# A change to a kernel

A Trainium2 kernel in raw Bass. Each change is traced through the code before it is run; then its result is given, and at the end why.

## The inputs

From the reference program:

~~~python
kernel_name = 'mk_macaron_d1_jaxref_r8_2dbc9f'
~~~

The reference program's inputs, by name, type and shape:

~~~text
L0_attn_q: float32 [2, 512, 512]
L0_attn_w_qkv: float32 [6144, 512]
L0_attn_w_dense: float32 [512, 4096]
L0_ffn_gate_w: float32 [16, 512]
L0_ffn_w_gate_up: float32 [16, 256, 512]
L0_ffn_w_down: float32 [16, 512, 128]
L0_ffn_shared_w_gate_up: float32 [1024, 512]
L0_ffn_shared_w_down: float32 [512, 512]
~~~

## The kernel

This version passes the check below. Parts that the changes do not touch are left out, as marked.

~~~python
from contextlib import ExitStack
from collections import namedtuple
import concourse.bass as bass
from concourse import mybir
F32 = mybir.dt.float32
F32R = mybir.dt.float32r
U32 = mybir.dt.uint32
I32 = mybir.dt.int32
ALU = mybir.AluOpType
ACT = mybir.ActivationFunctionType
AX_X = mybir.AxisListType.X
P = 128
BATCH, SEQ, HID = 2, 512, 512
TOK = BATCH * SEQ
TT = TOK // P
HC = HID // P
NEXP, INTER = 16, 128
NSH = 4
HALF = TT // BATCH
SLOTS = NSH * BATCH
BEFORE = 6
# ... lines 22 to 37 left out
def build(nc, x_in, ffn_w, gate_w, wq, wkv, wd, out):
    keep = ExitStack()
    with keep:
# ... lines 41 to 67 left out
        wtop = sb("wtop", [P, TT, 2], F32)
# ... lines 69 to 110 left out
        with ExitStack() as st:
# ... lines 112 to 114 left out
            with ExitStack() as sub:
                yg = sb("yg", [P, TT, 2, HID], F32, sub)
# ... lines 117 to 144 left out
        ffn = [sems(f"ffn{n}", "gu_hi gu_lo dn_hi dn_lo g_mm u_mm silu mul act_hi act_lo d_mm added")
               for n in range(2)]
        moe = [sems(f"moe{n}", "weights x_mm x_out gu_mm silu mul h_mm h_out y_mm y_out added")
               for n in range(2)]
        tile_part = sems("tile_part", "front_hi front_lo front_mm back_hi middle_lo back_lo dn_hi dn_lo x_lo h_lo")
        gathered = [sem(f"gathered{t}") for t in range(TT)]
        tile_in = [sem(f"tile_in{k}") for k in range(RING)]
        tile_out = [sem(f"tile_out{k}") for k in range(RING)]
        att = sems("att", "w_hi w_lo proj_mm proj_hi proj_out s_mm masked exp inv normed t_mm t_hi t_lo "
                          "pv_mm pv_hi pv_lo o_mm added")
        stored = sem("stored")
        def wait(eng, s, value):
            if isinstance(value, int) and value <= 0:
                return
            eng.wait_ge(s, value)
        block = keep.enter_context(nc.Block())
        def norm_bank(n, t):
            if n == 1:
                return t if t < HALF else 2 * (t % 2)
# ... lines 164 to 210 left out
            flat = "p c d -> p (c d)"
            base = 6 + 10 * g
            if k == 4:
                for r in range(G):
                    n = base + 3 + r if exists(8 * g + k, 0, UNITS - 9) else base + 1 + r
                    cut(wds[r][0][:], wds[r][1][:], raw_d[:, r], n)
            if exists(8 * g + k, 0, UNITS - 9):
                if k == 3:
                    cut(wks[0][:].rearrange(flat), wks[1][:].rearrange(flat), raw_kv[:, 0].rearrange(flat), base + 1)
                    cut(wvs[0][:].rearrange(flat), wvs[1][:].rearrange(flat), raw_kv[:, 1].rearrange(flat), base + 2)
                if 4 <= k <= 7:
                    r = k - 4
                    cut(wqs[r][0][:].rearrange(flat), wqs[r][1][:].rearrange(flat), raw_q[:, r].rearrange(flat),
                        base + 7 + r)
        @block.sync
        def _(sp):
            xv = x_in.rearrange("(t p) h -> p t h", p=P)
            for pair_at, s in enumerate((loaded.x0, loaded.x1, loaded.x2, loaded.x3)):
                part = slice(2 * pair_at, 2 * pair_at + 2)
                sp.dma_start(x[:, part, :], xv[:, part, :]).then_inc(s, 16)
            sp.dma_start(gw_raw[:], gate_w).then_inc(loaded.gate, 16)
            def load_shared(n, e):
                f = ffn[n]
                if e >= 2:
                    sp.wait_ge(f.dn_hi, e - 1)
                    sp.wait_ge(f.dn_lo, e - 1)
                sp.dma_start(raw_w[e % 2][:], ffn_w[NEXP + e]).then_inc(raw_loaded[e % 2], 16)
            def load_tile(n, it, k):
                j = 4 * it + k
                wait(sp, moe[n].x_mm, j - RING + 1)
                sp.dma_start(xn[:, k, :], x_rows[bass.ds(j * P, P), :]).then_inc(tile_in[k], 16)
            def store_tile(n, it, k):
                j = 4 * it + k
                sp.wait_ge(moe[n].y_out, j + 1)
                sp.dma_start(y_rows[bass.ds(j * P, P), :], xn[:, RING + k, :]).then_inc(tile_out[k], 16)
            def feed_forward(n):
                if n == 1:
                    sp.wait_ge(att.pv_mm, UNITS)
                for e in range(2):
                    load_shared(n, e)
                if n == 1:
                    sp.wait_ge(att.o_mm, UNITS)
                if n == 0:
                    sp.wait_ge(consts.zero, 1)
                    sp.dma_start(x_rows.rearrange("(j p) h -> p j h", p=P),
                                 experts[:, (NEXP - 1) * FW:(NEXP - 1) * FW + HID].unsqueeze(1).to_broadcast([P, TILES, HID])
                                 ).then_inc(route[n].cleared, 16)
                def load_expert(e):
                    sp.dma_start(experts[:, e * FW:(e + 1) * FW], ffn_w[e]).then_inc(moe[n].weights, 16)
                for e in range(NEXP // 2):
                    if e == 4:
                        load_shared(n, 2)
                    load_expert(e)
                load_shared(n, 3)
                sp.wait_ge(moe[n].weights, LOADED_HALF)
                if n == 0:
                    sp.wait_ge(route[n].cleared, 16)
                for e in range(NEXP // 2, NEXP // 2 + EARLY[n]):
                    load_expert(e)
                sp.wait_ge(route[n].scattered, 2 * TT * 16)
                for k in range(4):
                    load_tile(n, 0, k)
                left = list(range(NEXP // 2 + EARLY[n], NEXP))
                for it in (1, 2):
                    for k in range(4):
                        load_tile(n, it, k)
                        for e in left[:4 if it == 1 and k == 0 else 1]:
                            load_expert(left.pop(0))
                        store_tile(n, it - 1, k)
                with sp.Fori(3, TILES // 4) as it:
                    for k in range(4):
                        load_tile(n, it, k)
                        store_tile(n, it - 1, k)
                last = TILES // 4
                for k in range(4):
                    if k < TILES % 4:
                        load_tile(n, last, k)
                    store_tile(n, last - 1, k)
                for k in range(TILES % 4):
                    store_tile(n, last, k)
# ... lines 291 to 296 stand in the diff
                wait(sp, att.w_hi, 6 + 10 * (g - 1))
                wait(sp, att.w_lo, 6 + 10 * (g - 1))
                sp.dma_start(raw_kv[:], wkv[bass.ds(g, 1)].rearrange("a p k c d -> (a p) k c d")).then_inc(loaded.kv, 16)
                sp.dma_start(raw_q[:], wq[bass.ds(g, 1)].rearrange("a p r c d -> (a p) r c d")).then_inc(loaded.q, 16)
                wait(sp, att.w_hi, 6 + 10 * (g - 1) + 6)
                wait(sp, att.w_lo, 6 + 10 * (g - 1) + 6)
                sp.dma_start(raw_d[:], wd[bass.ds(g, 1)].rearrange("a p r h -> (a p) r h")).then_inc(loaded.d, 16)
            feed_forward(1)
            for t in range(TT):
                sp.wait_ge(moe[1].added, 4 * (t // 2) + 3 + t % 2)
                sp.dma_start(out[t * P:(t + 1) * P, :], x[:, t, :]).then_inc(stored, 16)
            sp.wait_ge(stored, TT * 16)
        @block.gpsimd
        def _(pool):
            nc.gpsimd.memset(experts[:, (NEXP - 1) * FW:(NEXP - 1) * FW + HID], 0.0).then_inc(consts.zero, 1)
            nc.gpsimd.memset(ident[:], 0.0).then_inc(consts.mem, 1)
            nc.gpsimd.memset(ones[:], 1.0).then_inc(consts.mem, 1)
            nc.gpsimd.memset(below[:], 1.0).then_inc(consts.mem, 1)
            nc.gpsimd.memset(earlier[:], 1.0).then_inc(consts.mem, 1)
            nc.gpsimd.iota(counts_i[:], pattern=[[1, TILES + 3]], base=0, channel_multiplier=0).then_inc(consts.mem, 1)
            pool.wait_ge(consts.mem, 5)
            nc.gpsimd.affine_select(out=ident[:], in_=ident[:], compare_op=ALU.not_equal, fill=1.0, base=0,
                                    pattern=[[-1, P]], channel_multiplier=1).then_inc(consts.ident, 1)
            nc.gpsimd.affine_select(out=below[:], in_=below[:], compare_op=ALU.is_gt, fill=0.0, base=0,
                                    pattern=[[1, P]], channel_multiplier=-1).then_inc(consts.below, 1)
            nc.gpsimd.affine_select(out=earlier[:], in_=earlier[:], compare_op=ALU.is_gt, fill=0.0, base=0,
                                    pattern=[[1, NEXP], [-1, NEXP]], channel_multiplier=0).then_inc(consts.earlier, 1)
            nc.gpsimd.tensor_copy(counts[:], counts_i[:]).then_inc(consts.counts, 1)
            def low_gu(n, e):
                pool.wait_ge(ffn[n].gu_hi, e + 1)
                nc.gpsimd.tensor_tensor(wgu[1][:].rearrange("p c k i -> p (c k i)"), raw_w[e % 2][:, 0:GU],
                                        wgu[0][:].bitcast(F32).rearrange("p c k i -> p (c k i)"),
                                        ALU.subtract).then_inc(ffn[n].gu_lo, 1)
            def low_dn(n, e):
                pool.wait_ge(ffn[n].dn_hi, e + 1)
                nc.gpsimd.tensor_tensor(wdn[1][:], raw_w[e % 2][:, GU:FW], wdn[0][:].bitcast(F32),
                                        ALU.subtract).then_inc(ffn[n].dn_lo, 1)
            def routed(n):
                base = n * TILES
                def back(par, at, count):
                    pool.wait_ge(tile_part.back_hi, base + count)
                    nc.gpsimd.tensor_tensor(tback[par][1][:, FRONT:], experts[:, bass.ds(at + 2 * FRONT, GU - 2 * FRONT)],
                                            tback[par][0][:, FRONT:].bitcast(F32),
                                            ALU.subtract).then_inc(tile_part.back_lo, 1)
                def step(it, k, at, there):
                    j, par = 4 * it + k, k % 2
                    if exists(j, 0, TILES - 2):
                        back(1 - par, at[k + 1], j + 2)
                    if exists(j, 0, TILES - 1):
                        pool.wait_ge(tile_part.dn_hi, base + j + 1)
                        nc.gpsimd.tensor_tensor(tdn[par][1][:], experts[:, bass.ds(at[k] + GU, HID)],
                                                tdn[par][0][:].bitcast(F32),
                                                ALU.subtract).then_inc(tile_part.dn_lo, 1)
                low_gu(n, NSH - 1)
                back(0, places(pool, 0)[0][0], 1)
                low_dn(n, NSH - 1)
                tile_steps(pool, step)
            def feed_forward(n):
                low_gu(n, 0)
                pool.wait_ge(route[n].rows, 1)
                if n == 0:
                    pool.wait_ge(route[n].cleared, 16)
                for t in range(TT):
                    for m in range(2):
                        nc.gpsimd.indirect_dma_start(
                            out=x_rows, out_offset=bass.IndirectOffsetOnAxis(ap=rows[:, t, m:m + 1], axis=0),
                            in_=xn[:, t, :], in_offset=None).then_inc(route[n].scattered, 16)
                routed(n)
                for k in range(RING):
                    pool.wait_ge(tile_out[k], copies(n + 1, k, 0))
                pool.wait_ge(moe[n].y_mm, TILES)
                for t in range(TT):
                    for m in range(2):
                        nc.gpsimd.indirect_dma_start(
                            out=yg[:, t, m, :], out_offset=None, in_=y_rows,
                            in_offset=bass.IndirectOffsetOnAxis(ap=rows[:, t, m:m + 1], axis=0)
                        ).then_inc(gathered[t], 16)
            def slot(g, k):
                u = 8 * g + k
                r = k % 4
                if exists(u, 0, UNITS - 1):
                    for i in (3, 2, 0, 1):
                        if i == 3:
                            wait(pool, att.inv, u + 1)
                        s = sp_[k % 2][:, TRI[i]:TRI[i + 1]]
                        nc.gpsimd.tensor_tensor(s, s, pinv[k % 2][:, i:i + 1].to_broadcast([P, P * (i + 1)]),
                                                ALU.mult).then_inc(att.normed, 1)
                cuts(g, k, low_part)
            def low_part(hi, lo, raw, count):
                wait(pool, att.w_hi, count)
                nc.gpsimd.tensor_tensor(lo, raw, hi.bitcast(F32), ALU.subtract).then_inc(att.w_lo, 1)
            feed_forward(0)
            pool.wait_ge(moe[0].y_mm, TILES)
# ... lines 390 to 397 left out
        def _(act):
            def roots(n, h):
                act.wait_ge(norm[n].var, h + 1)
                part = slice(HALF * h, HALF * h + HALF)
                nc.scalar.activation(root[:, part], rvar[:, part], ACT.Sqrt).then_inc(norm[n].root, 1)
            def turned_norm(n, h):
                for t in range(HALF * h, HALF * h + HALF):
# ... lines 405 to 415 left out
            def cut_gu(n, e):
                f = ffn[n]
                act.wait_ge(raw_loaded[e % 2], 16 * (n * NSH // 2 + e // 2 + 1))
                wait(act, f.u_mm, 2 * e)
                nc.scalar.activation(wgu[0][:].rearrange("p c k i -> p (c k i)"), raw_w[e % 2][:, 0:GU],
                                     ACT.Copy).then_inc(f.gu_hi, 1)
            def cut_dn(n, e):
                f = ffn[n]
                wait(act, f.d_mm, 4 * 2 * e)
                nc.scalar.activation(wdn[0][:], raw_w[e % 2][:, GU:FW], ACT.Copy).then_inc(f.dn_hi, 1)
            def shared(n, first, last):
                f = ffn[n]
                for s in range(first, last):
                    par = s % 2
                    act.wait_ge(f.g_mm, s + 1)
                    wait(act, f.act_lo, s - 1)
                    if s == 1:
                        act.wait_ge(route[n].turned, 1)
                    nc.scalar.activation(sg[par][:], bank[par][:], ACT.Silu).then_inc(f.silu, 1)
                    if s % 2 and s // 2 + 1 < NSH:
                        cut_gu(n, s // 2 + 1)
                    act.wait_ge(f.mul, s + 1)
                    wait(act, f.d_mm, 4 * (s - 1))
                    nc.scalar.activation(ab[par][0][:], sg[par][:], ACT.Copy).then_inc(f.act_hi, 1)
                    if s % 2 == 0 and s and s != BEFORE:
                        cut_dn(n, s // 2)
            def routed(n):
                m = moe[n]
# ... lines 444 to 455 left out
                def step(it, k, at, there):
                    j, par = 4 * it + k, k % 2
                    if exists(j, 0, TILES - 2):
                        wait(act, m.gu_mm, j)
# ... lines 460 to 468 left out
                    if exists(j, 0, TILES - 1):
                        act.wait_ge(m.gu_mm, j + 1)
                        nc.scalar.activation(ht[:], bank[par][:, 0:INTER], ACT.Silu).then_inc(m.silu, 1)
                        if isinstance(j, int) and j == 0:
                            act.wait_ge(ffn[n].dn_lo, NSH)
                        wait(act, m.y_mm, j - 1)
# ... lines 475 to 479 left out
                act.wait_ge(ffn[n].dn_lo, NSH - 1)
                front(at[0])
                turned(0, 1)
                cut_dn(n, BEFORE // 2)
                tile_steps(act, step, loads=True)
            def attention():
                def high_part(hi, lo, raw, count):
                    nc.scalar.activation(hi, raw, ACT.Copy).then_inc(att.w_hi, 1)
                def high_parts(g, k):
# ... lines 489 to 495 left out
                    if k == 4:
                        act.wait_ge(loaded.d, 16 * (g + 1))
                        wait(act, att.o_mm, u - 4)
                    cuts(g, k, high_part)
                def turned_hi(u, n, lo_col, hi_col, b):
                    act.wait_ge(att.t_mm, 3 * u + n + 1)
                    if n == 0:
                        wait(act, att.pv_mm, u)
                    nc.scalar.activation(pT[0][:, lo_col:hi_col], bank[b][:, 0:hi_col - lo_col],
                                         ACT.Copy).then_inc(att.t_hi, 1)
                def slot(g, k):
# ... lines 507 to 522 left out
                    if exists(u, 1, UNITS):
                        ru, bu = (k - 1) % 4, ((k - 1) // 4) % 2
                        act.wait_ge(att.pv_mm, u)
                        wait(act, att.o_mm, u - 1 - ru - 4)
# ... lines 527 to 550 left out
            def feed_forward(n):
# ... lines 552 to 562 left out
                shared(n, 0, 1)
                router(n)
                shared(n, 1, BEFORE)
                routed(n)
                shared(n, BEFORE, SLOTS)
# ... lines 568 to 571 left out
        def _(dve):
            def normalise(n, h):
                s = norm[n]
                part = slice(HALF * h, HALF * h + HALF)
                count = [(2 * HALF + 5) * (n * BATCH + h)]
# ... lines 577 to 580 left out
                if n == 1:
                    dve.wait_ge(moe[0].added, 2 * HALF * (h + 1))
                if n == 2:
                    dve.wait_ge(att.added, UNITS - HALF * (1 - h))
                for t in range(HALF * h, HALF * h + HALF):
# ... lines 586 to 589 left out
                for t in range(HALF * h, HALF * h + HALF):
                    dve.wait_ge(norm_chain, count[0] - HALF + 1 + t % HALF)
                    nc.vector.bn_aggr(mv[:, t, :], stats[:, t, :]).then_inc(norm_chain, 1)
                count[0] += HALF
                dve.wait_ge(norm_chain, count[0])
                then(nc.vector.tensor_scalar(veps[:, part], mv[:, part, 1], EPS, None, ALU.add))
                nc.vector.reciprocal(rvar[:, part], veps[:, part]).then_inc(s.var, 1)
                dve.wait_ge(s.root, h + 1)
                then(nc.vector.tensor_tensor(newt[:, part], root[:, part], root[:, part], ALU.mult))
                then(nc.vector.tensor_tensor(newt[:, part], newt[:, part], veps[:, part], ALU.mult))
                then(nc.vector.tensor_scalar(newt[:, part], newt[:, part], -0.5, 1.5, ALU.mult, ALU.add))
                then(nc.vector.tensor_tensor(rstd[:, part], newt[:, part], root[:, part], ALU.mult))
                for t in range(HALF * h, HALF * h + HALF):
                    nc.vector.tensor_scalar(xn[:, t, :], x[:, t, :], mv[:, t, 0:1], rstd[:, t:t + 1], ALU.subtract,
                                            ALU.mult).then_inc(s.mul, 1)
            def turned_norm(n, h):
                s = norm[n]
                for t in range(HALF * h, HALF * h + HALF):
                    dve.wait_ge(s.hi, t + 1)
                    nc.vector.tensor_tensor(xnT[1][:, :, t * P:(t + 1) * P],
                                            bank[norm_bank(n, t)][:].rearrange("p (c t) -> p c t", c=HC),
                                            xnT[0][:, :, t * P:(t + 1) * P].bitcast(F32),
                                            ALU.subtract).then_inc(s.lo, 1)
            def router(n):
                s = route[n]
                count = [0]
                def then(ins):
                    count[0] += 1
                    ins.then_inc(s.chain, 1)
                    dve.wait_ge(s.chain, count[0])
                logits = bank[7][:, 0:TT * NEXP].rearrange("p (t e) -> p t e", e=NEXP)
                dve.wait_ge(s.turned, 1)
                then(nc.vector.tensor_reduce(lmax[:], logits, AX_X, ALU.max))
                nc.vector.tensor_tensor(lsub[:], logits, lmax[:].unsqueeze(2).to_broadcast([P, TT, NEXP]),
                                        ALU.subtract).then_inc(s.sub, 1)
                dve.wait_ge(s.exp, 1)
                then(nc.vector.tensor_reduce(lsum[:], lexp[:], AX_X, ALU.add))
                then(nc.vector.reciprocal(lrec[:], lsum[:]))
                then(nc.vector.tensor_tensor(prob[:], lexp[:], lrec[:].unsqueeze(2).to_broadcast([P, TT, NEXP]),
                                             ALU.mult))
                for t in range(TT):
                    last = nc.vector.max(top8[:, t, :], prob[:, t, :])
                then(last)
                for t in range(TT):
                    last = nc.vector.max_index(idx8[:, t, :], top8[:, t, :], prob[:, t, :])
                then(last)
                then(nc.vector.tensor_copy(idxf[:], idx8[:]))
                then(nc.vector.tensor_tensor(tsum[:], top8[:, :, 0], top8[:, :, 1], ALU.add))
                then(nc.vector.reciprocal(trec[:], tsum[:]))
                then(nc.vector.tensor_scalar(trec[:], trec[:], 0.5, None, ALU.mult))
                then(nc.vector.tensor_tensor(wtop[:], top8[:, :, 0:2], trec[:].unsqueeze(2).to_broadcast([P, TT, 2]),
                                             ALU.mult))
                dve.wait_ge(consts.counts, 1)
                for m in range(2):
                    then(nc.vector.tensor_tensor(hot[:, m], counts[:, 0:NEXP].unsqueeze(1).to_broadcast([P, TT, NEXP]),
                                                 idxf[:, :, m:m + 1].to_broadcast([P, TT, NEXP]), ALU.is_equal))
                nc.vector.tensor_tensor(chosen[:], hot[:, 0], hot[:, 1], ALU.add).then_inc(s.chosen, 1)
                return then
            def place(n, then):
                s = route[n]
                rank = bank[3][:, 0:TT * NEXP].rearrange("p (t e) -> p t e", e=NEXP)
                total = bank[3][:, TT * NEXP:(TT + 1) * NEXP]
                dve.wait_ge(s.ranked, 1)
                then(nc.vector.tensor_scalar(tsum[:], counts[:, 0:TT], float(P), None, ALU.mult))
                then(nc.vector.tensor_tensor(wide[:, 0:TT, :], total.unsqueeze(1).to_broadcast([P, TT, NEXP]),
                                             tsum[:].unsqueeze(2).to_broadcast([P, TT, NEXP]), ALU.is_gt))
                then(nc.vector.tensor_reduce(ntile[:], wide[:, 0:TT, :].rearrange("p t e -> p e t"), AX_X, ALU.add))
                then(nc.vector.tensor_tensor(wide[:, 0:NEXP, :], earlier[:],
                                             ntile[:].unsqueeze(1).to_broadcast([P, NEXP, NEXP]), ALU.mult))
                then(nc.vector.tensor_reduce(ahead[:], wide[:, 0:NEXP, :], AX_X, ALU.add))
                then(nc.vector.tensor_tensor(upto[:], ahead[:], ntile[:], ALU.add))
                then(nc.vector.tensor_scalar(ahead[:], ahead[:], float(P), None, ALU.mult))
                then(nc.vector.tensor_tensor(spot[:], rank, ahead[:].unsqueeze(1).to_broadcast([P, TT, NEXP]), ALU.add))
                then(nc.vector.tensor_tensor(hot[:], hot[:], spot[:].unsqueeze(1).to_broadcast([P, 2, TT, NEXP]),
                                             ALU.mult))
                then(nc.vector.tensor_reduce(rowf[:], hot[:], AX_X, ALU.add))
                then(nc.vector.tensor_copy(rows[:].rearrange("p t m -> p m t"), rowf[:]))
                then(nc.vector.tensor_tensor(wide[0:1], counts[0:1].unsqueeze(2).to_broadcast([1, TILES + 3, NEXP]),
                                             upto[0:1].unsqueeze(1).to_broadcast([1, TILES + 3, NEXP]), ALU.is_gt))
                then(nc.vector.tensor_reduce(tilef[:], wide[0:1], AX_X, ALU.add))
                then(nc.vector.tensor_scalar(tilef[:], tilef[:], float(NEXP - 1), None, ALU.min))
                span = RING * (WORDS - 1) + 1
                then(nc.vector.tensor_copy(wordf[:], tilef[:, 1:1 + span:RING]))
                for m in range(1, RING + 1):
                    then(nc.vector.scalar_tensor_tensor(out=wordf[:], in0=tilef[:, 1 + m:1 + m + span:RING],
                                                        scalar=float(NEXP ** m), in1=wordf[:], op0=ALU.mult,
                                                        op1=ALU.add))
                nc.vector.tensor_copy(tile_w[:], wordf[:]).then_inc(s.rows, 1)
            def low_gu(n, e):
                dve.wait_ge(ffn[n].gu_hi, e + 1)
                nc.vector.tensor_tensor(wgu[1][:].rearrange("p c k i -> p (c k i)"), raw_w[e % 2][:, 0:GU],
                                        wgu[0][:].bitcast(F32).rearrange("p c k i -> p (c k i)"),
                                        ALU.subtract).then_inc(ffn[n].gu_lo, 1)
            def low_dn(n, e):
                dve.wait_ge(ffn[n].dn_hi, e + 1)
                nc.vector.tensor_tensor(wdn[1][:], raw_w[e % 2][:, GU:FW], wdn[0][:].bitcast(F32),
                                        ALU.subtract).then_inc(ffn[n].dn_lo, 1)
            def add_down(n, s):
                f = ffn[n]
                for t in range(HALF):
# ... lines 690 to 695 stand in the diff
                f = ffn[n]
                for s in range(first, last):
                    par = s % 2
                    dve.wait_ge(f.silu, s + 1)
                    dve.wait_ge(f.u_mm, s + 1)
                    nc.vector.tensor_tensor(sg[par][:], sg[par][:], bank[2 + par][:], ALU.mult).then_inc(f.mul, 1)
                    if s % 2 and s // 2 + 1 < NSH and s != BEFORE - 1:
                        low_gu(n, s // 2 + 1)
                    dve.wait_ge(f.act_hi, s + 1)
                    nc.vector.tensor_tensor(ab[par][1][:], sg[par][:], ab[par][0][:].bitcast(F32),
                                            ALU.subtract).then_inc(f.act_lo, 1)
                    if s and s != BEFORE:
                        add_down(n, s - 1)
                    if s % 2 == 0 and s and s != BEFORE:
                        low_dn(n, s // 2)
            def routed(n):
                m = moe[n]
                base = n * TILES
                def turned(par, count):
                    dve.wait_ge(m.x_out, count)
                    nc.vector.tensor_tensor(xT[par][1][:].rearrange("p c t -> p (c t)"), bank[2 + par][:],
                                            xT[par][0][:].bitcast(F32).rearrange("p c t -> p (c t)"),
                                            ALU.subtract).then_inc(tile_part.x_lo, 1)
                def front(at, count):
                    dve.wait_ge(tile_part.front_hi, base + count)
                    nc.vector.tensor_tensor(tfront[1][:], experts[:, bass.ds(at, FRONT)],
                                            tfront[0][:].bitcast(F32), ALU.subtract).then_inc(tile_part.front_lo, 1)
                def middle(par, at, count):
                    dve.wait_ge(tile_part.back_hi, base + count)
                    nc.vector.tensor_tensor(tback[par][1][:, 0:FRONT], experts[:, bass.ds(at + FRONT, FRONT)],
                                            tback[par][0][:, 0:FRONT].bitcast(F32),
                                            ALU.subtract).then_inc(tile_part.middle_lo, 1)
                def step(it, k, at, there):
                    j, par = 4 * it + k, k % 2
                    if exists(j, 1, TILES):
                        dve.wait_ge(m.h_out, j)
                        nc.vector.tensor_tensor(hT[1][:], bank[4 + 1 - par][:, 0:P],
                                                hT[0][:].bitcast(F32),
                                                ALU.subtract).then_inc(tile_part.h_lo, 1)
                    if exists(j, 0, TILES - 2):
                        turned(1 - par, j + 2)
                        front(at[k + 1], j + 2)
                    if exists(j, 0, TILES - 1):
                        dve.wait_ge(m.silu, j + 1)
                        nc.vector.tensor_tensor(ht[:], ht[:], bank[par][:, INTER:2 * INTER],
                                                ALU.mult).then_inc(m.mul, 1)
                    if exists(j, 0, TILES - 2):
                        middle(1 - par, at[k + 1], j + 2)
                    if exists(j, 1, TILES):
                        dve.wait_ge(m.y_mm, j)
                        if exists(j, RING + 1, TILES):
                            dve.wait_ge(tile_out[(k - 1) % 4], copies(n, (k - 1) % 4, it + (k - 1) // 4))
                        nc.vector.tensor_copy(xn[:, RING + (k - 1) % 4, :], bank[6 + 1 - par][:]).then_inc(m.y_out, 1)
                at = places(dve, 0)[0]
                middle(0, at[0], 1)
                front(at[0], 1)
                turned(0, 1)
# ... lines 753 to 769 stand in the diff
                    nc.vector.tensor_tensor(pT[1][:, lo_col:hi_col], bank[b][:, 0:hi_col - lo_col],
                                            pT[0][:, lo_col:hi_col].bitcast(F32), ALU.subtract).then_inc(att.t_lo, 1)
                def low(dst, src, hi, s):
                    nc.vector.tensor_tensor(dst, src, hi.bitcast(F32), ALU.subtract).then_inc(s, 1)
                def slot(g, k):
                    u, par, r, b = 8 * g + k, k % 2, k % 4, (k // 4) % 2
                    quad = 2 * g + k // 4
                    if exists(u, 0, UNITS - 1):
                        for n, (i, bk, c) in enumerate(((3, 3, 0), (2, 4, 0), (0, 4, 384), (1, 5, 0))):
                            if n != 2:
                                dve.wait_ge(att.s_mm, 3 * u + (0, 1, 1, 2)[n] + 1)
                                nc.vector.memset(idle[:, n:n + 1], 0.0)
                            w = P * (i + 1)
                            nc.vector.tensor_tensor_reduce(sp_[par][:, TRI[i]:TRI[i + 1]], bank[bk][:, c:c + w],
                                                           causal[:, 512 - w:512], -SCORE_SCALE, 3.0e38, ALU.add,
                                                           ALU.min, nmax[par][:, i:i + 1]).then_inc(att.masked, 1)
                    if exists(u, 1, UNITS):
                        turned_lo(u - 1, 0, COL[0], COL[1], 6)
                        turned_lo(u - 1, 1, COL[1], COL[2], 7)
                    if exists(u, 0, UNITS - 1):
                        dve.wait_ge(att.exp, 4 * u + 4)
                        nc.vector.reciprocal(pinv[par][:], psumr[par][:]).then_inc(att.inv, 1)
                    if exists(u, 1, UNITS):
                        turned_lo(u - 1, 2, COL[2], TRI[ST], 6)
                    if exists(u, 0, UNITS - 2):
                        dve.wait_ge(att.proj_hi, 3 + 6 * quad + qpos(u, r, (0, 1, 3, 4)) + 1)
                        low(qT[1][:], bank[0][:], qT[0][:], att.proj_out)
                    if exists(u, 5, UNITS + 4):
                        tile = (3, 4, 5, 6, 7, 0, 1, 2)[k % 8]
                        dve.wait_ge(att.o_mm, u - 4)
                        nc.vector.tensor_tensor(x[:, tile, :], o_bank(u)[:], x[:, tile, :], ALU.add).then_inc(att.added, 1)
                    if exists(u, 1, UNITS):
                        ru, bu = (k - 1) % 4, ((k - 1) // 4) % 2
                        dve.wait_ge(att.pv_hi, u)
                        low(oT[bu][ru][1][:], bank[1][:], oT[bu][ru][0][:], att.pv_lo)
                    if isinstance(u, int) and u == 0:
                        normalise(1, 1)
                    if isinstance(u, int) and u == 1:
                        turned_norm(1, 1)
                    if exists(u, 0, UNITS - 5):
                        if r == 1:
                            dve.wait_ge(att.proj_hi, 3 + 6 * quad + 2 + 1)
                            low(kT[1 - b][1][:], bank[0][:], kT[1 - b][0][:], att.proj_out)
                        if r == 2:
                            dve.wait_ge(att.proj_mm, PROJ_AHEAD + 7 * quad + XPOS[2] + 1)
                            nc.vector.tensor_copy(vT[:], bank[0][:]).then_inc(att.proj_out, 1)
                        if r == 3:
                            dve.wait_ge(att.proj_hi, 3 + 6 * quad + 5 + 1)
                            low(vv[1 - b][1][:].rearrange("p c d -> p (c d)"), bank[0][:],
                                vv[1 - b][0][:].rearrange("p c d -> p (c d)"), att.proj_out)
                dve.wait_ge(consts.causal, 1)
                dve.wait_ge(att.proj_hi, 1)
                low(kT[0][1][:], bank[0][:], kT[0][0][:], att.proj_out)
                dve.wait_ge(att.proj_mm, 2)
                nc.vector.tensor_copy(vT[:], bank[3][:]).then_inc(att.proj_out, 1)
                dve.wait_ge(att.proj_hi, 2)
                low(qT[1][:], bank[4][:], qT[0][:], att.proj_out)
                dve.wait_ge(att.proj_hi, 3)
                low(vv[0][1][:].rearrange("p c d -> p (c d)"), bank[0][:],
                    vv[0][0][:].rearrange("p c d -> p (c d)"), att.proj_out)
                att_slots(dve, slot)
                normalise(2, 0)
                att_tail(slot)
            def feed_forward(n):
                if n == 0:
                    normalise(2 * n, 0)
                turned_norm(2 * n, 0)
                if n == 0:
                    dve.wait_ge(route[n].gate_hi, 1)
                    nc.vector.tensor_tensor(gw[1][:], gw_raw[:], gw[0][:].bitcast(F32),
                                            ALU.subtract).then_inc(route[n].gate_lo, 1)
                normalise(2 * n, 1)
                turned_norm(2 * n, 1)
                low_dn(n, 0)
                shared(n, 0, 1)
                then = router(n)
                shared(n, 1, 2)
# ... lines 847 to 864 stand in the diff
                if n == 0:
                    pe.wait_ge(consts.ident, 1)
                for t in range(HALF * h, HALF * h + HALF):
                    pe.wait_ge(norm[n].mul, t + 1)
                    wait(pe, norm[n].lo, t - 1 if n == 1 and h == 1 else t - 3)
                    for c in range(HC):
                        last = nc.tensor.transpose(bank[norm_bank(n, t)][:, c * P:(c + 1) * P], xn[:, t, c * P:(c + 1) * P],
                                                   ident[:])
                    last.then_inc(norm[n].transposed, 1)
            def router(n):
                if n == 0:
                    pe.wait_ge(route[n].gate_lo, 1)
                for b in range(BATCH):
                    pe.wait_ge(norm[2 * n].lo, HALF * (b + 1))
                    m = 0
                    for c in range(HC):
                        for a, z in PARTS:
                            last = nc.tensor.matmul(bank[1 + 2 * b][0:NEXP, :], gw[a][:, c, :],
                                                    xnT[z][:, c, b * SEQ:(b + 1) * SEQ],
                                                    start=(m == 0), stop=(m == 3 * HC - 1))
                            m += 1
                    last.then_inc(route[n].logits, 1)
                for t in range(TT):
                    if t % HALF == 0:
                        pe.wait_ge(route[n].out, t // HALF + 1)
                    last = nc.tensor.transpose(bank[7][:, t * NEXP:(t + 1) * NEXP], logT[t // HALF][:, t % HALF * P:(t % HALF + 1) * P],
                                               ident[0:NEXP, 0:NEXP])
                last.then_inc(route[n].turned, 1)
            def gate_up(n, s):
                f, tb, par = ffn[n], s % 2, s % 2
                pe.wait_ge(f.gu_lo, s // 2 + 1)
                pe.wait_ge(norm[2 * n].lo, HALF * (tb + 1))
                wait(pe, f.mul, s - 1)
                for half, done in ((0, f.g_mm), (1, f.u_mm)):
                    if half == 1 and s == 3:
                        pe.wait_ge(route[n].rows, 1)
                    m = 0
                    for c in range(HC):
                        for a, b in PARTS:
                            last = nc.tensor.matmul(bank[2 * half + par][:], wgu[a][:, c, half, :],
                                                    xnT[b][:, c, tb * SEQ:(tb + 1) * SEQ],
                                                    start=(m == 0), stop=(m == 3 * HC - 1))
                            m += 1
                    last.then_inc(done, 1)
            def down(n, s):
                f = ffn[n]
                pe.wait_ge(f.dn_lo, s // 2 + 1)
                pe.wait_ge(f.act_lo, s + 1)
                for t in range(HALF):
                    wait(pe, f.added, HALF * (s - 1) + t + 1)
                    if s == 0 and t == 3:
                        pe.wait_ge(route[n].sub, 1)
                    for m, (a, b) in enumerate(PARTS):
                        last = nc.tensor.matmul(bank[4 + t][:], ab[s % 2][a][:, t * P:(t + 1) * P],
                                                wdn[b][:], start=(m == 0), stop=(m == 2))
                    last.then_inc(f.d_mm, 1)
            def rank(n):
                pe.wait_ge(route[n].chosen, 1)
                pe.wait_ge(consts.earlier, 1)
                pe.wait_ge(ffn[n].mul, 2)
                flat = chosen[:].rearrange("p t e -> p (t e)")
                nc.tensor.matmul(bank[3][:, 0:TT * NEXP], below[:], flat, start=True, stop=False,
                                 skip_group_check=True)
                for t in range(TT):
                    last = nc.tensor.matmul(bank[3][:, (t + 1) * NEXP:(TT + 1) * NEXP], ones[:],
                                            chosen[:, t, :].unsqueeze(1).to_broadcast([P, TT - t, NEXP]),
                                            start=False, stop=(t == TT - 1), skip_group_check=True)
                last.then_inc(route[n].ranked, 1)
            def turn(n, k, it, par, count):
                pe.wait_ge(tile_in[k], copies(n, k, it + 1))
                wait(pe, tile_part.x_lo, n * TILES + count - 2)
                for c in range(HC):
                    last = nc.tensor.transpose(bank[2 + par][:, c * P:(c + 1) * P], xn[:, k, c * P:(c + 1) * P],
                                               ident[:])
                last.then_inc(moe[n].x_mm, 1)
            def routed(n):
                m = moe[n]
                base = n * TILES
                def step(it, k):
                    j, par = 4 * it + k, k % 2
                    if exists(j, 0, TILES - 2):
                        turn(n, (k + 1) % 4, it + (k + 1) // 4, 1 - par, j + 2)
                    if exists(j, 1, TILES):
                        pe.wait_ge(m.mul, j)
                        if isinstance(j, int) and j == 1:
                            pe.wait_ge(ffn[n].added, HALF * BEFORE)
                        wait(pe, tile_part.h_lo, base + j - 2)
                        nc.tensor.transpose(bank[4 + 1 - par][:, 0:P], ht[:], ident[:]).then_inc(m.h_mm, 1)
                    if exists(j, 0, TILES - 1):
                        pe.wait_ge(tile_part.x_lo, base + j + 1)
                        pe.wait_ge(tile_part.front_lo, base + j + 1)
                        wait(pe, m.mul, j - 1)
# ... lines 957 to 970 left out
                    if exists(j, 1, TILES):
                        pe.wait_ge(tile_part.h_lo, base + j)
                        pe.wait_ge(tile_part.dn_lo, base + j)
                        wait(pe, m.y_out, j - 2)
# ... lines 975 to 985 left out
            def attention():
                def project(w, b, before, into=bank[0]):
                    wait(pe, att.proj_out, before)
# ... lines 989 to 995 left out
                def turn_value(before):
                    wait(pe, att.proj_out, before)
# ... lines 998 to 1005 left out
                def slot(g, k):
# ... lines 1007 to 1009 left out
                    if exists(u, 0, UNITS - 1):
# ... lines 1011 to 1014 left out
                        for n, (bk, tiles) in enumerate(((3, ((3, 0),)), (4, ((2, 0), (0, 384))), (5, ((1, 0),)))):
                            wait(pe, att.masked, 4 * (u - 1) + (1, 3, 4)[n])
# ... lines 1017 to 1021 left out
                    if exists(u, 1, UNITS):
                        pe.wait_ge(att.normed, 4 * u)
                        wait(pe, att.t_lo, 3 * (u - 1))
                        turn(1 - par, 0, 6, 0).then_inc(att.t_mm, 1)
                        turn(1 - par, 1, 7, 0).then_inc(att.t_mm, 1)
                    if exists(u, 0, UNITS - 2):
                        if k == 7:
                            pe.wait_ge(att.w_lo, 6 + 10 * g + 7)
                        elif k < 3:
                            wait(pe, att.w_lo, 6 + 10 * (g - 1) + 8 + k)
# ... lines 1032 to 1036 left out
                    if exists(u, 5, UNITS + 4):
# ... lines 1038 to 1041 left out
                        wait(pe, att.added, UNITS - HALF if isinstance(u, int) and u > UNITS else u - 5)
# ... lines 1043 to 1051 left out
                    if exists(u, 1, UNITS):
                        bu = ((k - 1) // 4) % 2
                        wait(pe, att.pv_lo, u - 1)
# ... lines 1055 to 1077 left out
                pe.wait_ge(norm[1].lo, HALF)
# ... lines 1079 to 1083 left out
                pe.wait_ge(ffn[0].added, HALF * SLOTS)
# ... lines 1085 to 1088 left out
            def feed_forward(n):
# ... lines 1090 to 1096 left out
                for s in range(2, BEFORE):
# ... lines 1098 to 1100 left out
                down(n, BEFORE - 1)
                routed(n)
                for s in range(BEFORE, SLOTS):
                    gate_up(n, s)
                    if s == BEFORE + 1:
                        pe.wait_ge(moe[n].y_out, TILES)
                    if s > BEFORE:
                        down(n, s - 1)
                down(n, SLOTS - 1)
# ... lines 1110 to 1141 left out
~~~

## The check

Each version is built for the chip and then run in the instruction-level simulator with its race detector on. The run must end, and the outputs must be finite and agree with the reference within bounds. A version can fail by a data race, a semaphore race, a deadlock, NaN or inf, wrong values, a read of memory that it has not written, or a refusal by the build. The simulator fills memory that was never written with NaN and refuses most reads of bytes that still belong to an earlier tile.

## Change 1, to the kernel above

~~~diff
--- before.py
+++ after.py
@@ -291,6 +291,7 @@
             feed_forward(0)
             sp.wait_ge(moe[0].y_mm, TILES)
             sp.dma_start(raw_kv[:], wkv[0]).then_inc(loaded.kv, 16)
+            sp.wait_ge(gathered[HALF - 1], 2 * 16)
             sp.dma_start(raw_q[:], wq[0]).then_inc(loaded.q, 16)
             sp.dma_start(raw_d[:], wd[0]).then_inc(loaded.d, 16)
             with sp.Fori(1, KV) as g:
@@ -690,6 +691,8 @@
                     tile = HALF * (s % 2) + t
                     dve.wait_ge(f.d_mm, HALF * s + t + 1)
                     wait(dve, f.added, HALF * (s - 2) + t + 1)
+                    if s == SLOTS - 2 and t < 2:
+                        dve.wait_ge(moe[n].added, 3 + t)
                     nc.vector.scalar_tensor_tensor(out=x[:, tile, :], in0=bank[4 + t][:], scalar=0.5,
                                                    in1=x[:, tile, :], op0=ALU.mult, op1=ALU.add).then_inc(f.added, 1)
             def shared(n, first, last):
@@ -753,17 +756,17 @@
                 add_down(n, BEFORE - 1)
                 dve.wait_ge(route[n].scattered, 2 * TT * 16)
                 tile_steps(dve, step)
-            def combine(n, h):
-                dve.wait_ge(ffn[n].added, HALF * (SLOTS - 1 + h))
-                for t in range(HALF * h, HALF * h + HALF, 2):
-                    for m in range(2):
-                        for tile in (t, t + 1):
-                            if m == 0:
-                                dve.wait_ge(gathered[tile], 2 * 16 * (n + 1))
-                            wait(dve, moe[n].added, 2 * t + 2 * m - 1 + tile - t)
-                            nc.vector.scalar_tensor_tensor(out=x[:, tile, :], in0=yg[:, tile, m, :],
-                                                           scalar=wtop[:, tile, m:m + 1], in1=x[:, tile, :],
-                                                           op0=ALU.mult, op1=ALU.add).then_inc(moe[n].added, 1)
+            def combine(n, t):
+                for m in range(2):
+                    for tile in (t, t + 1):
+                        if m == 0:
+                            dve.wait_ge(gathered[tile], 2 * 16 * (n + 1))
+                            dve.wait_ge(ffn[n].added, HALF * (SLOTS - 4) + tile + 1 if t == 0 else
+                                        HALF * (SLOTS - 2) + tile + 1)
+                        wait(dve, moe[n].added, 2 * t + 2 * m - 1 + tile - t)
+                        nc.vector.scalar_tensor_tensor(out=x[:, tile, :], in0=yg[:, tile, m, :],
+                                                       scalar=wtop[:, tile, m:m + 1], in1=x[:, tile, :],
+                                                       op0=ALU.mult, op1=ALU.add).then_inc(moe[n].added, 1)
             def attention():
                 def turned_lo(u, n, lo_col, hi_col, b):
                     dve.wait_ge(att.t_hi, 3 * u + n + 1)
@@ -847,18 +850,21 @@
                 place(n, then)
                 shared(n, 2, BEFORE)
                 routed(n)
-                shared(n, BEFORE, SLOTS)
+                shared(n, BEFORE, SLOTS - 1)
+                combine(n, 0)
+                shared(n, SLOTS - 1, SLOTS)
+                combine(n, 2)
             feed_forward(0)
-            combine(0, 0)
             normalise(1, 0)
             turned_norm(1, 0)
             add_down(0, SLOTS - 1)
-            combine(0, 1)
+            combine(0, 4)
+            combine(0, 6)
             attention()
             feed_forward(1)
-            combine(1, 0)
             add_down(1, SLOTS - 1)
-            combine(1, 1)
+            combine(1, 4)
+            combine(1, 6)
         @block.tensor
         def _(pe):
             def turn_norm(n, h):
~~~

### Trace

1. The hunks, in order.
 - SP, after `feed_forward(0)`: a wait `gathered[HALF - 1] >= 32` between the `raw_kv` and `raw_q` loads.
 - DVE `add_down`: for `s == SLOTS - 2` (6) and t = 0, 1, a wait `moe[n].added >= 3 + t` ahead of the update of `x[:, tile, :]`.
 - DVE `combine`: now takes a pair start t instead of a half; the old `ffn[n].added >= HALF * (SLOTS - 1 + h)` goes, and a per-tile wait on `ffn[n].added` takes its place. Buffers: `x`, `yg`, `wtop`.
 - DVE `feed_forward` and the calls after it: `combine(n, 0)` comes between slot 6 and slot 7 of `shared`, `combine(n, 2)` after slot 7, and pairs 4 and 6 after `add_down(n, SLOTS - 1)`. This holds for both n = 0 and n = 1.

2. SP's new wait: can it block for ever or be met by the wrong increments? For each tile, `gathered[t]` receives two DMAs of 16 in layer 0, so 32 means both landed in full. The gathers wait for `tile_out` and `moe[0].y_mm`. SP issued every layer 0 store of `tile_out` in `feed_forward(0)`, ahead of this wait. Pool's earlier waits in `routed` are on ACT work that needs neither `raw_q` nor this wait. Layer 1 adds to `gathered[3]` only after the attention, which needs `loaded.q`, issued after this wait. This closes.

3. `combine(n, 0)`, placed after slot 6. With HALF = 4, SLOTS = 8, the `ffn[n].added` waits are 4*4+0+1 = 17 for tile 0 and 18 for tile 1. `add_down(n, 4)` takes the count from 16 to 20 over tiles 0 to 3, so 17 and 18 are exactly its writes of tiles 0 and 1. `shared` at s = 6 makes no `add_down`, since `if s and s != BEFORE` is false; `add_down(n, 5)` ran in `routed`. No later `add_down` has touched these tiles yet.
 The chain on `moe[n].added`: waits are -1, 0, 1, 2 for (m0, tile 0), (m0, tile 1), (m1, tile 0), (m1, tile 1). Each m1 update waits for the m0 update of its own tile. After it the count is 4. The Trainium skill states that VectorE's pipeline does not make a same-engine read-after-write safe without a semaphore; here the semaphore is present.

4. Can DVE deadlock in that place? DVE now stands at `gathered[0] >= 32 * (n + 1)` before slot 7. The gathers need `tile_out` (SP, after `moe[n].y_out` from DVE's own `routed`, already issued), `y_mm`, and pool's `low_gu(n, 3)` and `low_dn(n, 3)`, which follow ACT's `cut_gu` at s = 5 and `cut_dn` inside `routed`. None of these needs DVE's slot 7. This closes.

5. `add_down(n, 6)`, called in `shared` at s = 7: tiles 0 to 3, `d_mm` 25 to 28, `added` 17 to 20. The new waits are 3 for tile 0 and 4 for tile 1. Increment 3 is (m1, tile 0), increment 4 is (m1, tile 1). So the update of tile 0 in `x` follows its combine. For n = 0 and n = 1 different `moe[n]` semaphores are used. Within DVE the chain closes.

6. `combine(n, 2)`: `ffn[n].added` waits 4*6+2+1 = 27 and 28, the writes of `add_down(n, 6)` to tiles 2 and 3. `moe` waits 3, 4, 5, 6; the m1 ones, 5 and 6, are the m0 updates of tiles 2 and 3. Count 8 afterwards. `combine(n, 4)`: waits 29 and 30, from `add_down(n, 7)`; `moe` waits 7, 8, 9, 10. `combine(n, 6)`: 31, 32; `moe` 11, 12, 13, 14. Final count 16. These close.

7. The order of the last writers of tiles 0 and 1 has changed: formerly the combine was last, now `add_down(n, 6)` is. Who relies on `moe[n].added` as the sign that `x` is final?
 - In layer 0, `normalise(1, 0)` waits `moe[0].added >= 8`. It is on DVE, which has by then waited `ffn[0].added >= 27` in `combine(0, 2)`, past 25 and 26, the new last writes of tiles 0 and 1. It closes.
 - `normalise(1, 1)` waits 16; tiles 4 to 7 still end with their combines. It closes.

8. In layer 1 the reader is SP: `sp.wait_ge(moe[1].added, 4 * (t // 2) + 3 + t % 2)` and then `sp.dma_start(out[t * P:(t + 1) * P, :], x[:, t, :])`. The diff does not alter it. For t = 0 the wait is 3, for t = 1 it is 4, for t = 2 it is 7.
 Count 3 is reached in `combine(1, 0)`, before `shared(n, SLOTS - 1, SLOTS)`. Does anything hold SP until `add_down(1, 6)` has written tile 0? SP has only finished its stores of the tile ring; its next instruction is this wait. `ffn[1].added` is never waited on by SP here. So the DMA reads `x[:, 0, :]` from count 3 on.
 DVE, in slot 7, then runs `nc.vector.scalar_tensor_tensor(out=x[:, tile, :], ...)` of `add_down(1, 6)` with tile = 0, waiting `d_mm >= 25` and `moe[1].added >= 3`. It waits on no `stored` increment. The read by the DMA and the write by DVE of the same SBUF bytes are thus unordered in both directions.

9. Is the overlap only theoretical? Both accesses are released by the same count 3, while DVE's write also lies behind the slot 7 multiply, `act_hi` and `act_lo`. The DMA may well read tile 0 before slot 6's down product is added, leaving out one shared contribution for those tokens. Tile 1 has the same fault with count 4. Tiles 2 and 3 (counts 7 and 8) come after `add_down(1, 6)`, seen through waits 27 and 28; tiles 4 to 7 likewise end with their combines.

10. Remaining place: PE's `down(n, 6)` waits `f.added >= 4*5 + t + 1`, from `add_down(n, 5)`, already done, so the moved combine does not close a cycle with the PE. Operands of the combine are those of the old form, SBUF only, and no allocation changes.

11. Weighing: the layer 0 orders and all counts inside DVE hold. The store of output tiles 0 and 1 still takes counts 3 and 4 as final, while `add_down(1, 6)` now writes those tiles afterwards. The missing order is there on every schedule, and the race detector should report it when the two accesses to `x` occur, ahead of any comparison, which would otherwise show wrong values. The forecast is a data race.

Verdict before the run: it fails with a data race (chance of passing: 3 in 100).

### Result

The version failed with a data race.

~~~text
RaceCondition: Single-core race (core 0)
WRITE(x) without proper synchronization with prior op READ(x) that updates stored to 16, but this WRITE only waited on stored >= 0. The prior op is SDMA packets on HWDGE queue of SP (qSPDynamicHW) engines 0,1,2,3,4,5,6,7,8,9,10,11,12,13,14,15 (#194 on engine 0).
Prior Instruction I-456 :  SP DMACopy wait:S[moe1_added]>=3 out=[dt.float32@out_x_set:[[512, 128], [1, 512]]] in=[dt.float32@x_set:[[4096, 128], [1, 512]]] queue=qSPDynamicHW mode=Copy oob_is_err=True cce_op=AluOpType.bypass single_packet=False ant_dge_precooked=True  update:S[stored]+=16
Current Instruction I-5885 : DVE TensorScalarPtr wait:S[moe1_added]>=3 out=[dt.float32@x_set:[[4096, 128], [1, 512]]] in=[dt.float32@bank4_set:[[512, 128], [1, 512]], 0.5, dt.float32@x_set:[[4096, 128], [1, 512]]] op0=AluOpType.mult reverse0=False op1=AluOpType.add reverse1=False apply_transpose=False is_tensor_scalar_addr=False is_scalar_tensor_tensor=True is_tensor_tensor_scan=False negate_second_output=False  update:S[ffn1_added]++1
~~~

## Trying a fix

Step 8 found it: I-456 is SP's store of `x[:, 0, :]`, released by `moe1_added >= 3`; I-5885 is `add_down(1, 6)` writing that tile and raising `ffn1_added`. SP must also wait for `ffn[1].added` 25 and 26 before storing tiles 0 and 1.

~~~diff
--- before.py
+++ after.py
@@ -306,4 +306,6 @@
             for t in range(TT):
                 sp.wait_ge(moe[1].added, 4 * (t // 2) + 3 + t % 2)
+                if t < 2:
+                    sp.wait_ge(ffn[1].added, HALF * (SLOTS - 2) + t + 1)
                 sp.dma_start(out[t * P:(t + 1) * P, :], x[:, t, :]).then_inc(stored, 16)
             sp.wait_ge(stored, TT * 16)
~~~

Counts 25 and 26 are the last writes of tiles 0 and 1, each behind its combine, so both stores now follow final data. Tiles 2 to 7 already end with their combines. The writes need no `stored` count, so no cycle appears. Later `ffn[1].added` increments follow the counted ones on DVE. The run had reached layer 1's slot 7, which leaves only its last combines unseen. Chance of passing: 93 in 100.

The patched version passed the check.

The patched version passed, though it was not run on a chip. The pass confirms that counts 25 and 26 cure the fault for both tiles; tile 1 was in no message. For t < 2 the kept `moe[1].added` wait is implied by them. The forecast's "leaves only its last combines unseen" is false: the other updates of `add_down(1, 6)`, all of `add_down(1, 7)`, most stores and the final comparison were also unseen.

## Why change 1 failed

The rule, from the code: a reader on another engine than the writer is released safely only if its waits together imply every write whose value it needs, and every other write to those bytes is ordered before or after the read. Before the change, `combine` first waited `ffn[n].added >= HALF * (SLOTS - 1 + h)`, 28 for h = 0, so any count of its own implied slot 6's updates. A run on a chip could go wrong too: the Trainium skill's architecture page says engines synchronise only through semaphores, so the store could send out tile 0 without slot 6's term.

The trace in hindsight. The forecast before the run was right, and step 8 decided it by finding that DVE "waits on no `stored` increment". The recounted numbers hold: combine waits 17 and 18, later ones 27 to 32, `d_mm` 25 to 28, `moe` count 16 at the end.

Step 9 extended the fault to tile 1, and the patched version guards that tile as well. Its pass also bears out, for the simulator, what steps 2 to 7 and 10 closed, whose lines the patch leaves alone.

To carry over. When a change moves one of two updates of a buffer ahead of the other, find every reader that takes a semaphore count as the sign of the final value, on other engines and DMA queues as well, and check that the reader's waits together still imply both updates.
